# A change to a kernel

A Trainium2 kernel in Tile. Each change is traced through the code before it is run; then its result is given, and at the end why.

## The inputs

From the reference program:

~~~python
kernel_name = 'mk_adj_resnorm_d2_adj_256_068f74'
~~~

The reference program's inputs, by name, type and shape:

~~~text
x: float32 [2708, 256]
adj: float32 [2708, 2708]
L0_gnn_W1: float32 [64, 256]
L0_gnn_W2: float32 [64, 64]
L0_gnn_W3: float32 [64, 256]
L0_gnn_U1: float32 [2, 256, 256]
L0_gnn_U2: float32 [2, 256, 256]
L0_gnn_ln_g: float32 [256]
L0_gnn_ln_b: float32 [256]
L1_gnn_W: float32 [4, 256, 64]
L1_gnn_a: float32 [4, 128, 1]
~~~

## The kernel

This version passes the check below. Parts that the changes do not touch are left out, as marked.

~~~python
from contextlib import ExitStack
import concourse.bass as bass
import concourse.tile as tile
from concourse import mybir
from concourse.masks import make_identity
from concourse._compat import with_exitstack
F32 = mybir.dt.float32
BF16 = mybir.dt.bfloat16
I32 = mybir.dt.int32
AF = mybir.ActivationFunctionType
ALU = mybir.AluOpType
AX = mybir.AxisListType
PSUM = bass.MemoryType.PSUM
P = 128
TOP_P = 0.9
LN_EPS = 1e-5
NEG_SLOPE = 0.2
CHUNK = 512
CHUNKS_0, SORTED_0 = 16, 56
CHUNKS_1, SORTED_1 = 28, 48
SEGS = 7
GUESS = (-15.51493, 1.904322, -0.01908268)
STEP = (0.8376, 6.606, 0.9177, 3.68, 3.28)
JUMP = (0.665, 13.0, 0.2)
NARROW = 26.0
SPEND_BETWEEN, SPEND_1 = 7, (7, 6, 7, 7, 6, 7)
HELD, WAITING = 6, 4
LN2 = 0.6931471805599453
Z_LOW, Z_HIGH = 1e-25, 1e30
@with_exitstack
def kernel_body(
    ctx: ExitStack,
    tc: tile.TileContext,
    x: bass.AP,
    adj: bass.AP,
    adjT: bass.AP,
    w1T: bass.AP,
    w2T: bass.AP,
    w3T: bass.AP,
    u1T: bass.AP,
    u2T: bass.AP,
    ln_g: bass.AP,
    ln_b: bass.AP,
    gat_w: bass.AP,
    gat_a: bass.AP,
    out: bass.AP,
):
    nc = tc.nc
    N, D = x.shape
    DA = w1T.shape[1]
    STEPS = u1T.shape[0]
    H, _, FO = gat_w.shape
    DC = D // P
    NT = (N + P - 1) // P
    rows = [P] * 16 + [110] * 6
    assert sum(rows) == N and len(rows) == NT
    off = [sum(rows[:t]) for t in range(NT + 1)]
    chunks = [(c, min(CHUNK, N - c)) for c in range(0, N, CHUNK)]
    HT = NT // 2
    groups = []
    for t in range(NT):
        if groups and len(groups[-1]) < 4 and rows[groups[-1][0]] == rows[t]:
            groups[-1].append(t)
        else:
            groups.append([t])
    assert STEPS == 2 and DC == 2 and DA == 64 and H * FO == D
    const = ctx.enter_context(tc.tile_pool(name="const", bufs=1))
    small = ctx.enter_context(tc.tile_pool(name="small", bufs=4))
    def by_tile(dst, src, nt0=0, nt1=NT):
        t = nt0
        while t < nt1:
            u = t
            while u < nt1 and rows[u] == rows[t]:
                u += 1
            nc.sync.dma_start(
                dst[: rows[t], t - nt0 : u - nt0, :],
                src[off[t] : off[u]].rearrange("(t p) d -> p t d", p=rows[t]),
            )
            t = u
    xe = const.tile([P, NT, D + 1], F32, name="xe")
    nc.gpsimd.memset(xe[:, :, D : D + 1], 1.0)
    wx = const.tile([P, DC, D + 2 * H], F32, name="wx")
    ident = const.tile([P, P], F32, name="ident")
    make_identity(nc, ident)
    offdiag = const.tile([P, P], F32, name="offdiag")
    nc.vector.tensor_scalar(offdiag, ident, -1.0, 1.0, op0=ALU.mult, op1=ALU.add)
    minus_half = const.tile([P, 1], F32, name="minus_half")
    nc.gpsimd.memset(minus_half, -0.5)
    sb, tj, s_src = (const.tile([P, NT, H], F32, name=k) for k in ("sb", "tj", "s_src"))
    kept = ctx.enter_context(tc.tile_pool(name="kept", bufs=1, space=bass.MemoryType.DRAM))
    vd = [kept.tile([P, D], F32, name=f"v_{t}") for t in range(NT)]
    bad = const.tile([1, 1], I32, name="bad")
    g_sb = const.tile([P, D], F32, name="g_sb")
    b_sb = const.tile([P, D], F32, name="b_sb")
    nc.scalar.dma_start(g_sb, ln_g.partition_broadcast(P))
    nc.scalar.dma_start(b_sb, ln_b.partition_broadcast(P))
    LATE = 2
    x_late = const.tile([P, LATE, D], F32, name="x_late")
    engines = {nc.tensor.engine, nc.scalar.engine, nc.vector.engine, nc.gpsimd.engine}
    def load_x(dst):
        step = 4
        for t0 in range(0, NT, step):
            by_tile(dst[:, t0:, 0:D], x, t0, min(t0 + step, NT))
    def layernorm(dst, src, m):
        st = small.tile([P, 6], F32, name="ln_st")
        nc.vector.bn_stats(st[:m], src)
        mv = small.tile([P, 2], F32, name="ln_mv")
        nc.vector.bn_aggr(mv[:m], st[:m])
        ve = small.tile([P, 1], F32, name="ln_ve")
        nc.gpsimd.tensor_scalar(ve[:m], mv[:m, 1:2], LN_EPS, None, op0=ALU.add)
        rs = small.tile([P, 1], F32, name="ln_rs")
        nc.gpsimd.tensor_tensor(rs[:m], ve[:m], minus_half[:m], op=ALU.pow)
        nc.vector.tensor_scalar(
            dst, src, mv[:m, 0:1], rs[:m], op0=ALU.subtract, op1=ALU.mult
        )
    def sources(t, pool, room):
        m = rows[t]
        tp = room()
        for c in range(DC):
            nc.tensor.transpose(tp[:, c, :m], xe[:m, t, c * P : (c + 1) * P], ident[:m, :m])
        xT = pool.tile([P, DC, P], F32, name="xT")
        nc.scalar.copy(xT[:, :, :m], tp[:, 0:DC, :m])
        yield
        wp = room().rearrange("p a b -> p (a b)")
        for c in range(DC):
            nc.tensor.matmul(
                wp[:m, : D + 2 * H], xT[:, c, :m], wx[:, c, :],
                start=(c == 0), stop=(c == DC - 1),
            )
        nc.scalar.activation(sb[:m, t, :], wp[:m, D : D + H], AF.Exp)
        nc.scalar.activation(tj[:m, t, :], wp[:m, D : D + H], AF.Exp, scale=NEG_SLOPE - 1.0)
        nc.scalar.copy(s_src[:m, t, :], wp[:m, D + H : D + 2 * H])
        vt = pool.tile([P, D], F32, name="cs")
        for h in range(H):
            cols = slice(h * FO, (h + 1) * FO)
            nc.scalar.activation(
                vt[:m, cols], wp[:m, cols], AF.Copy, scale=sb[:m, t, h : h + 1]
            )
        nc.sync.dma_start(vd[t][:m], vt[:m])
    def norms(t, xt):
        m = rows[t]
        hh = xe[:m, t, 0:D]
        for last in range(2):
            st = small.tile([P, 6], F32, name="ln_st")[:m]
            mv = small.tile([P, 2], F32, name="ln_mv")[:m]
            nc.vector.bn_stats(st, hh)
            nc.vector.bn_aggr(mv, st)
            yield
            ve = small.tile([P, 1], F32, name="ln_ve")[:m]
            rs = small.tile([P, 1], F32, name="ln_rs")[:m]
            nc.gpsimd.tensor_scalar(ve, mv[:, 1:2], LN_EPS, None, op0=ALU.add)
            nc.gpsimd.tensor_tensor(rs, ve, minus_half[:m], op=ALU.pow)
            yield
            nc.vector.tensor_scalar(
                hh, hh, mv[:, 0:1], rs, op0=ALU.subtract, op1=ALU.mult
            )
            yield
            if not last:
                nc.gpsimd.tensor_mul(hh, hh, g_sb[:m])
                nc.gpsimd.tensor_add(hh, hh, b_sb[:m])
                nc.gpsimd.tensor_add(hh, hh, xt[:m])
                yield
    GT = 8
    spans = [list(range(g, min(g + GT, NT))) for g in range(0, NT, GT)]
    GW = GT * rows[0]
    assert all(rows[t] == rows[span[0]] for span in spans for t in span)
    shared = [
        kept.tile([len(span) * H, rows[span[0]]], F32, name=f"shared{g}")
        for g, span in enumerate(spans)
    ]
    line = const.tile([GT * H, P], F32, name="line")
    def share(g, tr):
        span, m = spans[g], rows[spans[g][0]]
        k = len(span) * H
        nc.tensor.transpose(
            tr[:k, 0, :m],
            s_src[:m, span[0] : span[-1] + 1, :].rearrange("p t h -> p (t h)"), ident[:m, :m],
        )
        nc.scalar.activation(line[:k, :m], tr[:k, 0, :m], AF.Exp, scale=1.0 - NEG_SLOPE)
        nc.sync.dma_start(shared[g], line[:k, :m])
    def spread(g, r):
        lines = shared[g].rearrange("(t h) m -> h t m", h=H)
        n = len(spans[g]) * rows[spans[g][0]]
        for k in range(2):
            for h in range(2):
                nc.sync.dma_start(
                    r[k][:, h, :n].rearrange("p (t m) -> p t m", t=len(spans[g])),
                    lines[2 * k + h].partition_broadcast(P),
                )
    def room(pool):
        return [
            pool.tile([P, N], F32, name="e")[:, : 2 * GW].rearrange("p (h i) -> p h i", h=2)
            for _ in range(2)
        ]
    def turned(e, m, n, pool, ps, copy):
        grp = groups[n]
        tr = ps.tile([P, 4, P], F32, name="tr")
        for q, t in enumerate(grp):
            nc.tensor.transpose(
                tr[: rows[t], q, :m], e[:m, off[t] : off[t + 1]], ident[:m, :m]
            )
        eT = pool.tile([P, 4, P], F32, name="eT")
        k = rows[grp[0]]
        copy(eT[:k, : len(grp), :m], tr[:k, : len(grp), :m])
        return eT
    def weigh(acc, ahead, m, value, turn_next, between=None):
        for n, grp in enumerate(groups):
            eT, ahead = ahead, turn_next(n + 1)
            for q, t in enumerate(grp):
                nc.tensor.matmul(
                    acc, eT[: rows[t], q, :m], value(t),
                    start=(t == 0), stop=(t == NT - 1),
                )
            if between:
                between(n)
        return ahead
    def general_layer0():
        with ExitStack() as l0:
            rowp = l0.enter_context(tc.tile_pool(name="rowp", bufs=2))
            w0 = l0.enter_context(tc.tile_pool(name="w0", bufs=1))
            w1_sb = w0.tile([P, DC, DA], F32, name="w1_sb")
            w3_sb = w0.tile([P, DC, DA], F32, name="w3_sb")
            w2_sb = w0.tile([P, DA], F32, name="w2_sb")
            u_sb = w0.tile([P, STEPS, 2, DC, D], F32, name="u_sb")
            load_x(xe)
            nc.scalar.dma_start(w1_sb, w1T.rearrange("(c p) e -> p c e", p=P))
            nc.scalar.dma_start(w3_sb, w3T.rearrange("(c p) e -> p c e", p=P))
            for s in range(STEPS):
                nc.scalar.dma_start(w2_sb[s * DA : (s + 1) * DA, :], w2T)
            for s in range(STEPS):
                for k, u in enumerate((u1T, u2T)):
                    nc.scalar.dma_start(u_sb[:, s, k], u[s].rearrange("(c p) e -> p c e", p=P))
            NB = 24
            halves = w0.tile([P, NB], F32, name="halves")
            for k in range(NB):
                nc.gpsimd.memset(halves[:, k : k + 1], 2.0 ** (-k))
            keep = l0.enter_context(tc.tile_pool(name="keep", bufs=1))
            ep = l0.enter_context(tc.tile_pool(name="ep", bufs=2))
            wk = l0.enter_context(tc.tile_pool(name="wk", bufs=1))
            tpp = l0.enter_context(tc.tile_pool(name="tpp", bufs=4))
            adjp = l0.enter_context(tc.tile_pool(name="adjp", bufs=2))
            ps_lg = l0.enter_context(tc.tile_pool(name="ps_lg", bufs=2, space=PSUM))
            ps_tr = l0.enter_context(tc.tile_pool(name="ps_tr", bufs=2, space=PSUM))
            ps_ac = l0.enter_context(tc.tile_pool(name="ps_ac", bufs=2, space=PSUM))
            ps_sm = l0.enter_context(tc.tile_pool(name="ps_sm", bufs=2, space=PSUM))
            qT = keep.tile([P, N], F32, name="qT")
            kT = keep.tile([P, N], F32, name="kT")
            xf1 = keep.tile([P, NT, D], F32, name="xf1")
            xa1 = keep.tile([P, NT, D], F32, name="xa1")
            rinv = keep.tile([P, NT], F32, name="rinv")
            def project(s, t, src):
                m = rows[t]
                lo, hi = s * DA, (s + 1) * DA
                tp = ps_sm.tile([P, DC, P], F32, name="sm")
                for c in range(DC):
                    nc.tensor.transpose(tp[:, c, :m], src[:m, c * P : (c + 1) * P], ident[:m, :m])
                xT = rowp.tile([P, DC, P], F32, name="xT")
                nc.scalar.copy(xT[:, :, :m], tp[:, :, :m])
                pj = ps_sm.tile([P, 3, P], F32, name="sm")
                for n, w in enumerate((w1_sb, w3_sb)):
                    for c in range(DC):
                        nc.tensor.matmul(
                            pj[lo:hi, n, :m], w[:, c, :], xT[:, c, :m],
                            start=(c == 0), stop=(c == DC - 1),
                        )
                h1 = rowp.tile([P, P], F32, name="h1")
                nc.scalar.copy(h1[lo:hi, :m], pj[lo:hi, 0, :m])
                nc.scalar.copy(kT[lo:hi, off[t] : off[t + 1]], pj[lo:hi, 1, :m])
                nc.tensor.matmul(
                    pj[lo:hi, 2, :m], w2_sb[lo:hi, :], h1[lo:hi, :m], start=True, stop=True
                )
                nc.scalar.copy(qT[lo:hi, off[t] : off[t + 1]], pj[lo:hi, 2, :m])
            def scores(s, t):
                m = rows[t]
                lo, hi = s * DA, (s + 1) * DA
                e = ep.tile([P, N], F32, name="e")
                for c0, w in chunks:
                    lg = ps_lg.tile([P, CHUNK], F32, name="lg")
# ... lines 279 to 283 left out
                nmx = small.tile([P, 1], F32, name="nmx")
                nc.vector.tensor_reduce(nmx[:m], e[:m], axis=AX.X, op=ALU.max, negate=True)
                z = small.tile([P, 1], F32, name="z")
                nc.scalar.activation(e[:m], e[:m], AF.Exp, bias=nmx[:m], accum_out=z[:m])
                tau = small.tile([P, 1], F32, name="tau")
                nc.vector.tensor_scalar(tau[:m], z[:m], TOP_P, None, op0=ALU.mult)
                return e, tau
            def top_p(t, e, tau):
                m = rows[t]
                cand = small.tile([P, 1], F32, name="cand")
                mass = small.tile([P, 1], F32, name="mass")
                hit = small.tile([P, 1], F32, name="hit")
                nc.vector.memset(cand, 2.0 ** (-15 + 8))
                def evaluate():
                    scr = wk.tile([P, N], F32, name="scr")
                    nc.vector.scalar_tensor_tensor(
                        scr[:m], e[:m], cand[:m], e[:m],
                        op0=ALU.is_ge, op1=ALU.mult, accum_out=mass[:m],
                    )
# ... lines 303 to 313 left out
                bits = small.tile([P, NB], F32, name="bits")
# ... lines 315 to 332 left out
                same = wk.tile([P, N], BF16, name="same")
                n_same = small.tile([P, 1], F32, name="n_same")
# ... lines 335 to 338 left out
                ntheta = small.tile([P, 1], F32, name="ntheta")
                nc.vector.tensor_scalar(ntheta[:m], theta[:m], -1.0, None, op0=ALU.mult)
                rth = small.tile([P, 1], F32, name="rth")
                nc.vector.reciprocal(rth[:m], theta[:m])
                above = small.tile([P, 1], F32, name="above")
# ... lines 344 to 346 left out
                need = small.tile([P, 1], F32, name="need")
# ... lines 348 to 350 left out
                count = wk.tile([P, N], F32, name="scr")
# ... lines 352 to 361 left out
                rden = small.tile([P, 1], F32, name="rden")
                nc.vector.reciprocal(rden[:m], mass[:m])
                return rden
            def attend(t, e, rden, cur, dst):
                m = rows[t]
                ac = ps_ac.tile([P, CHUNK], F32, name="ac")
                def turn_next(n):
                    return turned(e, m, n, tpp, ps_tr, nc.scalar.copy) if n < len(groups) else None
                weigh(ac[:m, :D], turn_next(0), m, lambda j: cur[: rows[j], j, 0:D], turn_next)
                nc.scalar.activation(dst, ac[:m, :D], AF.Copy, scale=rden[:m])
            def walk(s, t, dst):
                m = rows[t]
                blk = adjp.tile([P, NT, P], F32, name="blk")
                by_tile(blk[:, :, :m], adjT[:, off[t] : off[t + 1]])
                cur, w = (xe, D + 1) if s == 0 else (xf1, D)
                ac = ps_ac.tile([P, CHUNK], F32, name="ac")
# ... lines 378 to 383 left out
                if s == 0:
                    rsum = small.tile([P, 1], F32, name="rsum")
                    nc.vector.tensor_scalar(rsum[:m], ac[:m, D : D + 1], 1.0, None, op0=ALU.add)
                    nc.vector.reciprocal(r, rsum[:m])
                own = rowp.tile([P, D], F32, name="own")
                nc.vector.tensor_add(own[:m], ac[:m, :D], cur[:m, t, 0:D])
                nc.vector.tensor_scalar(dst, own[:m], r, None, op0=ALU.mult)
            def finish(t, xf2, xa2):
                m = rows[t]
                terms = (xf1[:m, t, :], xa1[:m, t, :], xf2[:m], xa2[:m])
                yT = rowp.tile([P, STEPS * 2 * DC, P], F32, name="yT")
                for n in range(STEPS):
                    tp = ps_sm.tile([P, 2 * DC, P], F32, name="sm")
# ... lines 397 to 403 left out
                zp = ps_ac.tile([P, CHUNK], F32, name="ac")
# ... lines 405 to 411 left out
                hh = rowp.tile([P, D], F32, name="hh")
# ... lines 413 to 420 left out
            for s in range(STEPS):
                cur = xe if s == 0 else xa1
                ahead = scores(s, 0)
                for t in range(NT):
# ... lines 425 to 430 left out
                    else:
                        xf = rowp.tile([P, D], F32, name="xf2")
                        xa = rowp.tile([P, D], F32, name="xa2")
# ... lines 434 to 440 left out
            for t in range(NT):
                for _ in sources(t, rowp, lambda: ps_tr.tile([P, 4, P], F32, name="tr")):
                    pass
    def fast_layer0(ep, adjp):
        l0 = ExitStack()
        heldp, finp, rowp, w0, keep, sortp, tpp, wk = (
            l0.enter_context(tc.tile_pool(name=name, bufs=bufs))
# ... lines 448 to 452 left out
        ps_lg, ps_wk, ps_at, ps_tr = (
            l0.enter_context(tc.tile_pool(name=name, bufs=bufs, space=PSUM))
            for name, bufs in (("ps_lg", 2), ("ps_wk", 1), ("ps_at", 1), ("ps_tr", 2))
        )
        HN = N // 2
# ... lines 458 to 461 left out
        u_sb = w0.tile([P, 2, DC, STEPS, D], F32, name="u_sb")
        wkqk = w0.tile([P, DC, 3, DA], F32, name="wkqk")
        tmp = heldp.tile([P, D], F32, name="xa1")
        w1_raw = tmp[:, 0:P].rearrange("p (c e) -> p c e", c=DC)
        w2_sb = tmp[:DA, P : P + DA]
        w1_sb = heldp.tile([P, D], F32, name="xa1")[:DA].rearrange("p (c d) -> p c d", c=DC)
# ... lines 468 to 471 left out
        xm = keep.tile([P, NT, D], F32, name="xm")
# ... lines 473 to 476 left out
        def constant(name, value, width=1, pool=w0):
            c = pool.tile([P, width], F32, name=name)
            nc.gpsimd.memset(c, value)
            return c
# ... lines 481 to 485 left out
        place = w0.tile([P, 8], F32, name="place")
# ... lines 487 to 495 left out
        wants = const.tile([P, NT, SEGS], F32, name="wants")
        haves = const.tile([P, NT, SEGS], F32, name="haves")
        nc.gpsimd.memset(wants, 0.0)
        nc.gpsimd.memset(haves, 0.0)
        ba = keep.tile([P, NT, D], F32, name="ba")
        rinv = keep.tile([P, NT], F32, name="rinv")
        qT = keep.tile([P, N], F32, name="qT")
        dram = l0.enter_context(tc.tile_pool(name="dram", bufs=1, space=bass.MemoryType.DRAM))
        c1 = [dram.tile([P, D], F32, name=f"c1_{t}") for t in range(NT)]
        c2 = [dram.tile([P, D], F32, name=f"c2_{t}") for t in range(NT)]
        c3 = {t: dram.tile([P, D], F32, name=f"c3_{t}") for t in range(NT - WAITING)}
        kT = [wk.tile([P, HN], F32, name="junk"), keep.tile([P, HN], F32, name="kT1")]
        tr = ps_tr.tile([P, 4, P], F32, name="tr")
# ... lines 509 to 511 left out
        for c in range(DC):
            tr = ps_tr.tile([P, 4, P], F32, name="tr")
# ... lines 514 to 531 left out
        def turn(src, m, tp, copy, xT=None):
            if xT is None:
                xT = rowp.tile([P, DC, P], F32, name="xT")
            for c in range(DC):
                nc.tensor.transpose(
                    tp[:, c, :m], src[:m, c * P : (c + 1) * P], ident[:m, :m]
                )
            copy(xT[:, :, :m], tp[:, 0:DC, :m])
            return xT
        def scores(s, t):
            m = rows[t]
            cols = slice(off[t], off[t + 1])
            e = ep.tile([P, N], F32, name="e")
            halves = e.rearrange("p (h n) -> p h n", h=2)
            zp = small.tile([P, 3], F32, name="zp")
            for n, (c0, w) in enumerate(pieces):
                lg = ps_lg.tile([P, 2, CHUNK], F32, name="lg")
                for h in range(2):
                    part = slice(h * DA, (h + 1) * DA)
                    nc.tensor.matmul(
                        lg[:m, h, :w], qT[part, cols], kT[s][part, c0 : c0 + w],
                        start=True, stop=True,
                    )
# ... lines 555 to 566 left out
        def new(name, m):
            return small.tile([P, 1], F32, name=name)[:m]
        def tally(t, e, rth, func, name):
            m = rows[t]
            acc = new(name, m)
            junk = wk.tile([P, HN], F32, name="junk").bitcast(BF16)
            nc.scalar.activation(
                junk[:m], e[:m], func, scale=rth, bias=minus1[:m], accum_out=acc
            )
            return acc
# ... lines 577 to 608 left out
        def bound(t, e, z, tau, rth, sign, over):
# ... lines 610 to 626 left out
            scr = wk.tile([P, N], F32, name="scr")
# ... lines 628 to 633 left out
        def candidates(s, t, src):
            m = rows[t]
            size = -(-N // parts[s])
            cand = sortp.tile([P, CHUNKS_1, 8], F32, name="cand")[:m, : parts[s]]
            for n in range(parts[s]):
                if n == parts[s] // 2:
                    yield
                nc.vector.max(cand[:, n, :], src[:m, n * size : min(N, (n + 1) * size)])
            return cand
        def settle(s, t, e, cand, tau):
# ... lines 644 to 648 left out
            work = sortp.tile([P, CHUNKS_1 * 8], F32, name="work")[:m, : parts[s] * 8]
            top = sortp.tile([P, SORTED_0], F32, name="top")[:m, :want]
# ... lines 651 to 654 left out
            sums = sortp.tile([P, SORTED_0], F32, name="sums")[:m, :want]
# ... lines 656 to 666 left out
            if s:
                yield
                need = new("need", m)
                upto = small.tile([P, SEGS], F32, name="upto")[:m]
# ... lines 671 to 684 left out
                few = sortp.tile([P, SEGS, 8], F32, name="few")[:m]
                none = sortp.tile([P, SEGS, 8], F32, name="none")[:m]
# ... lines 687 to 695 left out
                key = wk.tile([P, N], F32, name="scr")
# ... lines 697 to 706 left out
        def search(s, t):
            e, z, tau = yield from scores(s, t)
            if s:
                seen = yield from survey(t, e, z, tau)
                src, rest = bound(t, e, z, tau, *seen)
            else:
                src, rest = e, tau
            yield
            cand = yield from candidates(s, t, src)
            yield
            ready[t] = e, (yield from settle(s, t, e, cand, rest))
        def walks():
# ... lines 719 to 722 left out
            def load(s, t, j0, j1):
                m = rows[t]
                blk = adjp.tile([P, NT - HT, P], F32, name="blk")
                by_tile(blk[:, :, :m], adjT[:, off[t] : off[t + 1]], j0, j1)
                return blk
            ahead = load(*queue[0])
            for n, (s, t, j0, j1) in enumerate(queue):
# ... lines 730 to 736 left out
                if j0 == 0:
                    ac = ps_wk.tile([P, CHUNK], F32, name="walk")
                    if s and t >= NT - LATE:
                        ca = x_late[:, t - NT + LATE, :]
                    else:
                        ca = finp.tile([P, D], F32, name="ca", bufs=4)
                    if s:
                        cb = finp.tile([P, D], F32, name="cb")
                        nc.sync.dma_start(ca[:m], x[off[t] : off[t + 1], :])
                        nc.sync.dma_start(cb[:m], c2[t][:m])
                        if t in c3:
                            assert t in stored
                            held[t] = finp.tile([P, D], F32, name="cc")
# ... lines 750 to 761 left out
        def after_walk0(t, ac, ca):
            m = rows[t]
            unfinished.add(t)
            r = rinv[:m, t : t + 1]
            xf = rowp.tile([P, D + 1], F32, name="xf")
            nc.vector.tensor_add(xf[:m], ac[:m, : D + 1], xe[:m, t, :])
            nc.vector.reciprocal(r, xf[:m, D : D + 1])
            yield
            nc.gpsimd.tensor_scalar(xf[:m, :D], xf[:m, :D], r, None, op0=ALU.mult)
            nc.gpsimd.tensor_add(xm[:m, t, :], xf[:m, :D], ca[:m])
            unfinished.remove(t)
        pair = []
        def after_attention0(t, xa):
            m = rows[t]
            yield
            if t % 2 == 0:
                pair[:] = [rowp.tile([P, DC, 2 * P], F32, name="xT2", bufs=1)]
            both = pair[0]
            xT = both[:, :, m * (t % 2) : m * (t % 2 + 1)]
            tp = ps_tr.tile([P, 4, P], F32, name="tr")
            turn(xa, m, tp, nc.scalar.copy, xT)
            yield
            if t % 2:
                pj = ps_tr.tile([P, 4, P], F32, name="tr").rearrange("p a b -> p (a b)")
# ... lines 786 to 788 left out
        def terms1(t, xT):
            m = rows[t]
            cy = ps_tr.tile([P, 4, P], F32, name="tr").rearrange("p a b -> p (a b)")
            for c in range(DC):
                nc.tensor.matmul(
                    cy[:m], xT[:, c, :], u_sb[:, 0, c].rearrange("p s e -> p (s e)"),
                    start=(c == 0), stop=(c == DC - 1),
                )
            cs = rowp.tile([P, D], F32, name="cs")
            nc.scalar.copy(cs[:m], cy[:m, 0:D])
            nc.scalar.copy(xe[:m, t, 0:D], cy[:m, D : 2 * D])
            nc.gpsimd.dma_start(c1[t][:m], cs[:m])
        def terms2(t, xT):
            m = rows[t]
            cy = ps_tr.tile([P, 4, P], F32, name="tr").rearrange("p a b -> p (a b)")
            for c in range(DC):
                nc.tensor.matmul(
                    cy[:m], xT[:, c, :m], u_sb[:, 1, c].rearrange("p s e -> p (s e)"),
                    start=(c == 0), stop=(c == DC - 1),
                )
            cs = rowp.tile([P, D], F32, name="cs")
            nc.scalar.copy(cs[:m], cy[:m, 0:D])
            nc.scalar.copy(ba[:m, t, :], cy[:m, D : 2 * D])
            nc.gpsimd.dma_start(c2[t][:m], cs[:m])
        def finish(t, ac, ca, cb):
            m = rows[t]
            xt = xe[:m, t, 0:D]
            xw = rowp.tile([P, D], F32, name="xw")[:m]
            nc.vector.tensor_add(xw, ac[:m, :D], xm[:m, t, :])
            yield
            nc.scalar.activation(xw, xw, AF.Copy, scale=rinv[:m, t : t + 1])
            while t not in held:
                yield
            nc.gpsimd.tensor_add(xt, ca[:m], cb[:m])
            nc.gpsimd.tensor_add(xt, xt, xw)
            nc.gpsimd.tensor_add(xt, xt, held.pop(t)[:m])
            if t < NT - LATE:
                yield
                yield from norms(t, ca)
                yield from sources(t, rowp, lambda: ps_tr.tile([P, 4, P], F32, name="tr"))
        going, doing, unfinished, stored = [], [], set(), set()
        ready, held = {}, {}
        stream = walks()
        owed = [0]
        def advance(parts):
            for g in list(parts):
                if next(g, parts) is parts:
                    parts.remove(g)
        def slot(spend, begin=None):
            advance(going)
            if begin and begin[1] < NT:
                going.append(search(*begin))
                next(going[-1])
            advance(doing)
            owed[0] += spend
            while owed[0] > 0:
                owed[0] -= 1
                if next(stream, True):
                    break
        ahead = []
        def step(s, cur, spend):
            first = None
            for t in range(NT):
                m = rows[t]
                e, rden = ready[t]
                ac = ps_at.tile([P, CHUNK], F32, name="att")
                if s and t == NT - 2:
                    share(0, ps_tr.tile([P, 4, P], F32, name="tr"))
                if s and t == NT - 1:
                    ahead.extend(room(ep))
                    spread(0, ahead)
                def between(n):
                    last = n == len(groups) - 1
                    if last:
                        xa = heldp.tile([P, D], F32, name="xa1")
                        nc.scalar.activation(xa[:m], ac[:m, :D], AF.Copy, scale=rden)
                        if s and t in c3:
                            nc.gpsimd.dma_start(c3[t][:m], xa[:m])
                            stored.add(t)
                        elif s:
                            held[t] = xa
                        else:
                            doing.append(after_attention0(t, xa))
                    slot(spend[n], (s, t + 3) if n == len(groups) - 2 else None)
                def turn_next(n):
                    u = t + n // len(groups)
                    if u == NT:
                        return None
                    return turned(ready[u][0], rows[u], n % len(groups), tpp, ps_tr, nc.scalar.copy)
                first = weigh(
                    ac[:m, :D], first or turn_next(0), m,
                    lambda j: cur[: rows[j], j, 0:D], turn_next, between,
                )
                ready.pop(t)
        def layer1_weights():
            tmp = wk.tile([P, N], F32, name="scr")
            wg = tmp[:, 0 : DC * D].rearrange("p (c h o) -> p c h o", c=DC, h=H)
            ga = tmp[:, DC * D : DC * D + 2 * D].rearrange("p (h o) -> p h o", h=H)
            pr = tmp[:, DC * D + 2 * D : DC * D + 3 * D].rearrange("p (h o) -> p h o", h=H)
            for c in range(DC):
                nc.sync.dma_start(
                    wg[:, c], gat_w[:, c * P : (c + 1) * P, :].rearrange("h p o -> p h o")
                )
            nc.sync.dma_start(
                ga.rearrange("p h o -> p (h o)"),
                gat_a.rearrange("h o u -> (h o u)").partition_broadcast(P),
            )
            for c in range(DC):
                nc.gpsimd.tensor_copy(wx[:, c, 0:D], wg[:, c].rearrange("p h o -> p (h o)"))
                for k in range(2):
                    lo = FO * (1 - k)
                    nc.vector.tensor_mul(pr, wg[:, c], ga[:, :, lo : lo + FO])
                    nc.vector.tensor_reduce(
                        wx[:, c, D + k * H : D + (k + 1) * H], pr, axis=AX.X, op=ALU.add
                    )
        x_turned = ba.rearrange("p t d -> p (t d)")[:, : DC * N].rearrange(
            "p (c n) -> p c n", c=DC
        )
        for grp in groups:
            k = rows[grp[0]]
            w, c0 = k * len(grp), off[grp[0]]
            tp = ps_lg.tile([P, 2, CHUNK], F32, name="lg")
            for c in range(DC):
                for q, t in enumerate(grp):
                    nc.tensor.transpose(
                        tp[:, c, q * k : (q + 1) * k], xm[:k, t, c * P : (c + 1) * P],
                        ident[:k, :k],
                    )
            xT = x_turned[:, :, c0 : c0 + w]
            nc.scalar.copy(xT[:, 0, :], tp[:, 0, :w])
            nc.vector.tensor_copy(xT[:, 1, :], tp[:, 1, :w])
            pj = ps_lg.tile([P, 2, CHUNK], F32, name="lg")[:, 0]
            project(0, c0, w, pj, xT, nc.scalar.copy, nc.vector.tensor_copy)
        with tc.manual_schedule(engines=engines):
            for n in range(10):
                slot(0, (0, n // 4) if n in (0, 4, 9) else None)
                for t in range(n * NT // 10, (n + 1) * NT // 10):
                    terms1(t, x_turned[:, :, off[t] : off[t + 1]])
            layer1_weights()
            step(0, xm, [0] * len(groups))
            while doing:
                slot(SPEND_BETWEEN)
            for t in range(3):
                for n in range(6):
                    slot(SPEND_BETWEEN, None if n else (1, t))
                    if (t, n) == (2, 2):
                        break
            step(1, ba, SPEND_1)
            owed[0] = 0
            while doing:
                slot(NT)
        def verdict(pt):
            good = small.tile([P, 2, NT], F32, name="good")
            for s, r in enumerate(sorted_):
                z, nxt, most, above, left = facts[s]
                ok, more = good[:, s, :], small.tile([P, NT], F32, name="more")
                nc.vector.tensor_tensor(ok, most, nxt, op=ALU.is_le)
                nc.vector.scalar_tensor_tensor(
                    ok, nxt, 0.0, ok, op0=ALU.is_gt, op1=ALU.mult
                )
                if s:
                    nc.vector.tensor_tensor(wants, wants, haves, op=ALU.min)
                    nc.vector.tensor_reduce(more, wants, axis=AX.X, op=ALU.max)
                    nc.vector.scalar_tensor_tensor(
                        ok, more, 8.0, ok, op0=ALU.is_le, op1=ALU.mult
                    )
                    nc.vector.tensor_tensor(more, most, nxt, op=ALU.is_equal)
                    nc.vector.tensor_add(above, above, left)
                    nc.vector.tensor_scalar(above, above, float(r), None, op0=ALU.is_lt)
                    nc.vector.tensor_mul(more, more, above)
                    nc.vector.scalar_tensor_tensor(
                        ok, more, 0.0, ok, op0=ALU.is_equal, op1=ALU.mult
                    )
                    nc.vector.scalar_tensor_tensor(
                        ok, left, float(r), ok, op0=ALU.is_lt, op1=ALU.mult
                    )
                else:
                    nc.vector.tensor_add(more, above, left)
                    nc.vector.scalar_tensor_tensor(
                        ok, more, float(r), ok, op0=ALU.is_equal, op1=ALU.mult
                    )
                nc.vector.scalar_tensor_tensor(
                    ok, z, Z_LOW, ok, op0=ALU.is_gt, op1=ALU.mult
                )
                nc.vector.scalar_tensor_tensor(
                    ok, z, Z_HIGH, ok, op0=ALU.is_lt, op1=ALU.mult
                )
            total = small.tile([P, 1], F32, name="total")
            nc.vector.tensor_reduce(
                total, good.rearrange("p s t -> p (s t)"), axis=AX.X, op=ALU.add
            )
            nc.tensor.matmul(pt, total, ones, start=True, stop=True)
            nc.vector.tensor_scalar(
                bad, pt, -1.0, float(2 * NT * P), op0=ALU.mult, op1=ALU.add
            )
        l0.close()
        return ahead, verdict
    def layer1(ep, adjp, r=None, verdict=None):
        l1 = ExitStack()
        pp, rp, pj, keep = (
            l1.enter_context(tc.tile_pool(name=name, bufs=bufs))
            for name, bufs in (("pp", 2), ("rp", 1), ("pj", 2), ("keep1", 1))
        )
        ps_u = l1.enter_context(tc.tile_pool(name="ps_u", bufs=2, space=PSUM))
        ps_v = l1.enter_context(tc.tile_pool(name="ps_v", bufs=1, space=PSUM))
        first = list(range(GT, NT - 2)) + list(range(GT)) + [NT - 2, NT - 1]
        v = {}
        for t in reversed(first):
            v[t] = keep.tile([P, H, FO], F32, name=f"v{t}")
        def aux():
            return ps_u.tile([P, H, P], F32, name="aux")
        def neighbours(g, j):
            k = rows[j]
            i0, i1 = off[spans[g][0]], off[spans[g][-1] + 1]
            bar = adjp.tile([P, NT - HT, P], F32, name="blk")
            bar = bar.rearrange("p t d -> p (t d)")[:k, : i1 - i0]
            nc.sync.dma_start(bar, adjT[off[j] : off[j + 1], i0:i1])
            nc.scalar.activation(bar, bar, AF.Sign)
            if j in spans[g]:
                own = bar[:, off[j] - i0 : off[j + 1] - i0]
                nc.gpsimd.tensor_mul(own, own, offdiag[:k, :k])
                nc.gpsimd.tensor_add(own, own, ident[:k, :k])
            nc.scalar.activation(bar, bar, AF.Square)
            return bar
        def settle(g, t, val, den, u, last):
            m = rows[t]
            cols = slice(off[t] - off[spans[g][0]], off[t + 1] - off[spans[g][0]])
            for q in range(2):
                nc.tensor.transpose(u[:m, q, :], val[:, q, cols], ident)
            nc.tensor.transpose(u[:m, 2, :], den[:, cols], ident)
            rden = small.tile([P, H], F32, name="rden")
            nc.vector.reciprocal(
                rden[:m], u[:m, 2, :].rearrange("p (h o) -> p h o", h=H)[:, :, 0]
            )
            res = pp.tile([P, H, FO], F32, name="res", bufs=3)
            sums = u[:m, 0:2, :].rearrange("p q (h o) -> p (q h) o", h=2)
            if last:
                nc.vector.tensor_tensor(
                    res[:m], sums, rden[:m].unsqueeze(2).to_broadcast([m, H, FO]), op=ALU.mult
                )
            else:
                for h in range(H):
                    nc.scalar.activation(
                        res[:m, h, :], sums[:, h, :], AF.Copy, scale=rden[:m, h : h + 1]
                    )
            yield
            flat = res[:m].rearrange("p h o -> p (h o)")
            nc.gpsimd.tensor_add(flat, flat, xe[:m, t, 0:D])
            yield
            st = small.tile([P, 6], F32, name="ln_st")[:m]
            mv = small.tile([P, 2], F32, name="ln_mv")[:m]
            nc.vector.bn_stats(st, flat)
            nc.vector.bn_aggr(mv, st)
            ve = small.tile([P, 1], F32, name="ln_ve")[:m]
            rs = small.tile([P, 1], F32, name="ln_rs")[:m]
            nc.gpsimd.tensor_scalar(ve, mv[:, 1:2], LN_EPS, None, op0=ALU.add)
            nc.gpsimd.tensor_tensor(rs, ve, minus_half[:m], op=ALU.pow)
            yield
            o = pp.tile([P, D], F32, name="o")[:m]
            nc.vector.tensor_scalar(
                o, flat, mv[:, 0:1], rs, op0=ALU.subtract, op1=ALU.mult
            )
            nc.sync.dma_start(out[off[t] : off[t + 1], :], o)
        if r is None:
            share(0, aux())
            r = room(ep)
            spread(0, r)
        order = [
            (g, n, j) for g in range(len(spans))
            for n, j in enumerate(range(NT) if g else first)
        ]
        cuts = []
        for span in spans:
            gw = off[span[-1] + 1] - off[span[0]]
            cuts.append([(c, min(CHUNK, gw - c)) for c in range(0, gw, CHUNK)])
        targets, masks, probs, acc = {0: r}, {}, {}, {}
        def mask(n):
            if n < len(order):
                g, _, j = order[n]
                if g == 0:
                    nc.sync.dma_start(
                        v[j][: rows[j]].rearrange("p h o -> p (h o)"), vd[j][: rows[j]]
                    )
                masks[n] = neighbours(g, j)
        def weights(n):
            if n < len(order):
                g, _, j = order[n]
                k, gw = rows[j], off[spans[g][-1] + 1] - off[spans[g][0]]
                probs[n] = [pj.tile([P, GW], F32, name=f"pt{h}") for h in range(H)]
                bar = masks.pop(n)
                for h, pt in enumerate(probs[n]):
                    nc.vector.scalar_tensor_tensor(
                        pt[:k, :gw], targets[g][h // 2][:k, h % 2, :gw], tj[:k, j, h : h + 1],
                        bar, op0=ALU.max, op1=ALU.mult,
                    )
        def values(n, heads):
            g, at, j = order[n]
            k, at = rows[j], dict(start=(at == 0), stop=(at == NT - 1), skip_group_check=True)
            for c, (c0, w) in enumerate(cuts[g]):
                for h in heads:
                    q = h % 2
                    nc.tensor.matmul(
                        acc[h // 2][c][q * FO : (q + 1) * FO, :w],
                        v[j][:k, h, :], probs[n][h][:k, c0 : c0 + w], **at,
                    )
        def denominators(n):
            g, at, j = order[n]
            k, at = rows[j], dict(start=(at == 0), stop=(at == NT - 1), skip_group_check=True)
            for c, (c0, w) in enumerate(cuts[g]):
                for h in range(H):
                    nc.tensor.matmul(
                        acc[2][c][h * 32 : (h + 1) * 32, :w],
                        sb[:k, j, h : h + 1].to_broadcast([k, 32]),
                        probs[n][h][:k, c0 : c0 + w], **at,
                    )
            del probs[n]
        def prepared(t):
            yield from norms(t, x_late[:, t - NT + LATE, :])
            yield from sources(t, pp, aux)
        late = [prepared(t) for t in range(NT - LATE, NT)] if verdict else []
        rest, running = [], []
        mask(0)
        mask(1)
        weights(0)
        for n, (g, i, j) in enumerate(order):
            span = spans[g]
            mask(n + 2)
            for part in list(late):
                if next(part, late) is late:
                    late.remove(part)
            for part in list(running):
                if next(part, running) is running:
                    running.remove(part)
            if rest and i >= 2 and i % 2 == 0:
                running.append(settle(*rest.pop(0)[:4], aux(), False))
                next(running[-1])
            if i == NT // 2 and g + 1 < len(spans):
                share(g + 1, aux())
                if g % 2:
                    targets[g + 1] = room(ep)
                else:
                    targets[g + 1] = [rp.tile([P, 2, GW], F32, name=f"r{q}") for q in range(2)]
                spread(g + 1, targets[g + 1])
            if i == 0:
                acc = [
                    [ps_v.tile([P, CHUNK], F32, name=f"acc{k}_{c}") for c in range(len(cuts[g]))]
                    for k in range(3)
                ]
            weights(n + 1)
            last = i == NT - 1
            if last:
                val = pp.tile([P, 2, GW], F32, name="val")
                den = pp.tile([P, GW], F32, name="den")
            for k in range(2):
                values(n, (2 * k, 2 * k + 1))
                if last:
                    for c, (c0, w) in enumerate(cuts[g]):
                        copy = nc.scalar.copy if c == 0 else nc.vector.tensor_copy
                        copy(val[:, k, c0 : c0 + w], acc[k][c][:, :w])
            denominators(n)
            if last:
                for c, (c0, w) in enumerate(cuts[g]):
                    copy = nc.scalar.copy if c == 0 else nc.vector.tensor_copy
                    copy(den[:, c0 : c0 + w], acc[2][c][:, :w])
                assert not rest and not late
                rest = [(g, t, val, den) for t in span]
            if verdict and (g, i) == (1, 3 * NT // 4 + 1):
                verdict(aux()[0:1, 0, 0:1])
        homes = [ps_v.tile([P, CHUNK], F32, name=f"acc{k}_{c}") for k in range(2) for c in range(2)]
        while rest or running:
            for part in list(running):
                if next(part, running) is running:
                    running.remove(part)
            if rest:
                u = homes.pop(0).rearrange("p (h m) -> p h m", h=H) if homes else aux()
                running.append(settle(*rest.pop(0), u, True))
                next(running[-1])
        l1.close()
    with ExitStack() as both:
        adjp = both.enter_context(tc.tile_pool(name="adjp", bufs=3))
        ep = both.enter_context(tc.tile_pool(name="ep", bufs=3))
        left = fast_layer0(ep, adjp)
        with tc.manual_schedule(engines=engines):
            layer1(ep, adjp, *left)
    flag = nc.values_load(bad[0:1, 0:1])
    with tc.If(flag > 0):
        general_layer0()
        with ExitStack() as again:
            adjp = again.enter_context(tc.tile_pool(name="adjp", bufs=3))
            ep = again.enter_context(tc.tile_pool(name="ep", bufs=3))
            layer1(ep, adjp)
_ARGS = [
    ("x", "x", None),
    ("adj", "adj", None),
    ("adjT", "adj", (1, 0)),
    ("w1T", "L0_gnn_W1", (1, 0)),
    ("w2T", "L0_gnn_W2", (1, 0)),
    ("w3T", "L0_gnn_W3", (1, 0)),
    ("u1T", "L0_gnn_U1", (0, 2, 1)),
    ("u2T", "L0_gnn_U2", (0, 2, 1)),
    ("ln_g", "L0_gnn_ln_g", None),
    ("ln_b", "L0_gnn_ln_b", None),
    ("gat_w", "L1_gnn_W", None),
    ("gat_a", "L1_gnn_a", None),
]
_OUT = ((2708, 256), "float32")
def kernel(**inputs):
    import numpy as _np
    import concourse.bacc as _bacc
    import concourse.tile as _tile
    from concourse import mybir as _mybir
    from concourse.bass_utils import run_bass_kernel_spmd as _run
    nc = _bacc.Bacc("TRN2", target_bir_lowering=False, num_devices=1)
    arrays, args = {}, []
    for name, source, order in _ARGS:
        a = _np.asarray(inputs[source])
        a = _np.ascontiguousarray(a if order is None else a.transpose(order))
        arrays[f"in_{name}_dram"] = a
        args.append(
            nc.dram_tensor(
                f"in_{name}_dram", a.shape, _mybir.dt.from_np(a.dtype), kind="ExternalInput"
            ).ap()
        )
    shape, dtype = _OUT
    dt = _mybir.dt.from_np(_np.dtype(dtype))
    args.append(nc.dram_tensor("out_0_dram", shape, dt, kind="ExternalOutput").ap())
    with _tile.TileContext(nc) as tc:
        kernel_body(tc, *args)
    r = _run(nc, [arrays], core_ids=[0])
    return r.results[0]["out_0_dram"]
~~~

## The check

Each version is built for the chip and then run in the instruction-level simulator with its race detector on. The run must end, and the outputs must be finite and agree with the reference within bounds. A version can fail by a data race, a semaphore race, a deadlock, NaN or inf, wrong values, a read of memory that it has not written, or a refusal by the build. The simulator fills memory that was never written with NaN and refuses most reads of bytes that still belong to an earlier tile. Tile gives a tile its slot at its first write; tiles of one tag take their slots in the order in which the code first writes them, while other ready work may be reordered; a deadlock over slots is found when the kernel is built.

## Change 1, to the kernel above

~~~diff
--- before.py
+++ after.py
@@ -94,7 +94,7 @@
     b_sb = const.tile([P, D], F32, name="b_sb")
     nc.scalar.dma_start(g_sb, ln_g.partition_broadcast(P))
     nc.scalar.dma_start(b_sb, ln_b.partition_broadcast(P))
-    LATE = 2
+    LATE = 4
     x_late = const.tile([P, LATE, D], F32, name="x_late")
     engines = {nc.tensor.engine, nc.scalar.engine, nc.vector.engine, nc.gpsimd.engine}
     def load_x(dst):
@@ -991,7 +991,7 @@
         )
         ps_u = l1.enter_context(tc.tile_pool(name="ps_u", bufs=2, space=PSUM))
         ps_v = l1.enter_context(tc.tile_pool(name="ps_v", bufs=1, space=PSUM))
-        first = list(range(GT, NT - 2)) + list(range(GT)) + [NT - 2, NT - 1]
+        first = list(range(GT, NT - LATE)) + list(range(GT)) + list(range(NT - LATE, NT))
         v = {}
         for t in reversed(first):
             v[t] = keep.tile([P, H, FO], F32, name=f"v{t}")
~~~

### Trace

1. Hunk 1: `LATE = 2` becomes 4. It resizes `x_late` to [128, 4, 256] F32 (4096 bytes per partition instead of 2048, const pool). It moves the branch `t >= NT - LATE` in `walks`, the branch `t < NT - LATE` in `finish`, and the list `late` with the index `t - NT + LATE`. Hunk 2: `first` in `layer1` is written with `LATE`, which touches the order of the source tiles and of the `v{t}` tiles.

2. Sizes: 16 tiles of 128 rows and 6 of 110 give N = 2708 and NT = 22. The late tiles are now 18, 19, 20, 21; they were 20 and 21. The index `t - NT + LATE` runs 0..3, inside `x_late`. Who fills those slices before `norms` reads them? In `walks`, `ca = x_late[:, t - NT + LATE, :]` followed by `nc.sync.dma_start(ca[:m], x[off[t] : off[t + 1], :])`; the same condition covers all four. Closed. Lines of `walks` are left out, but not these.

3. Space grows by 2 KiB per partition. Pool bufs of `fast_layer0` are in omitted lines, so the total cannot be formed.

4. Hunk 2: `first` = 8..17, 0..7, 18..21, which is 10 + 8 + 4 = 22 entries, each tile once. Is `vd[18]` stored before it is loaded? Tile 18 sits at position 18 of group 0, and `mask(n + 2)` loads it at n = 16. A generator `prepared(t)` has 4 + 3 yields in `norms` and one in `sources`, so the ninth `next` finishes it, at n = 8. The store is traced before the load; `tj` and `sb` too. `assert not rest and not late` at i = 21 holds.

5. `share(0, ...)` at t = NT - 2 reads `s_src` of tiles 0..7, which `finish` still prepares. Tiles 16..21 are shared while g = 1, after n = 8. Closed.

6. Four generators now run in lockstep: `for part in list(late): if next(part, late) is late`. Do the `small` tags hold? `ln_st`, `ln_mv`, `ln_ve`, `ln_rs` have four slots. At n = 0 four `ln_mv` are written; their last read is the `tensor_scalar` at n = 2, and the second set begins at n = 4. An exact fit. `settle` does not run until group 1. Closed.

7. Now `sources(t, pp, aux)`. `room()` is `ps_u.tile([P, H, P], F32, name="aux")` with bufs = 2; `xT = pool.tile([P, DC, P], F32, name="xT")` comes from `pp` with bufs = 2. The generator writes `xT` by `nc.scalar.copy(xT[:, :, :m], tp[:, 0:DC, :m])`, then yields; the matmuls that read `xT` come in the next call. Can four `xT` be open over one yield?

8. By hand, n = 7 (eighth call). Tile 18: tp18 takes aux slot A, is copied to xT18 (xT slot 0). Tile 19: tp19 in B, xT19 in slot 1. Tile 20: tp20 takes A once xT18's copy has read it; the transposes run. The copy into xT20 needs an xT slot: slot 0 is freed only after the matmuls of wp18, slot 1 after those of wp19; both are traced at n = 8. Tile 21: tp21 takes B; its copy waits likewise.

9. Could wp18 run first and free slot 0? Its `wp = room()` is the fifth aux tile, first written after tp20 and tp21. It needs A or B. A is released by the copy of tp20 into xT20, which waits for wp18's matmuls; B by the copy of tp21 into xT21, which waits for wp19's matmuls, later still. Thus wp18 waits for xT20's copy, and xT20's copy waits for wp18. First writes within a tag follow code order, so no reordering opens this, and `tc.manual_schedule` keeps the code's order besides. With two generators the two `xT` fitted and the cycle was absent: tp20, tp21 were both copied, then wp20 took a freed bank.

10. Does anything avoid the lockstep? `late` starts all generators at n = 0, the yields of `norms` depend only on `last`, and `verdict` is passed on the fast path. Other `aux` users (`share` at i = 11, `settle`) come later than n = 7. Nothing staggers them. The general path has `late = []` and is untouched.

11. Weighing: tile indices, DRAM order and `small` slots close. The 2 KiB of SBUF stays open only as an unformable total. The cycle over the `xT` and `aux` slots is certain on every schedule; the build should find it as a deadlock.

Verdict before the run: it deadlocks (chance of passing: 5 in 100).

### Result

The version deadlocked.

~~~text
DeadlockException: Deadlock detected!
Tile xT_11017 (needed by I-11018, InstTensorCopy from kernel.py::122) is waiting for a slot of tag 'xT' (without tag= or offset=, a tile's tag is its name) of pool 'pp' (bufs=2); all of that tag's slots are held by xT_11007, xT_11012.
Tile aux_11055 (needed by I-11056, InstMatmult from kernel.py::126) is waiting for a slot of tag 'aux' (without tag= or offset=, a tile's tag is its name) of pool 'ps_u' (bufs=2); all of that tag's slots are held by aux_11014, aux_11019.
Tile blk_11190 (needed by I-11191, InstDMACopy from kernel.py::1005) is waiting for a slot of tag 'blk' (without tag= or offset=, a tile's tag is its name) of pool 'adjp' (bufs=3); all of that tag's slots are held by blk_11049, blk_11128, blk_11159.
If the tiles on a line above must be live at the same time, raise bufs= for their tag or give some of them another tag.
  line 1215, in kernel: with _tile.TileContext(nc) as tc:
~~~

## Trying a fix

Steps 7 to 9 found it: xT_11017 is tile 20's, behind xT_11007 and xT_11012 of tiles 18 and 19; aux_11055 is wp18, behind aux_11014 and aux_11019, tp20 and tp21. Staggering pairs keeps it to at most two generators that hold an xT over the yield, and needs no extra space.

~~~diff
--- before.py
+++ after.py
@@ -1114,5 +1114,5 @@
             span = spans[g]
             mask(n + 2)
-            for part in list(late):
+            for part in late[: 2 * (n + 1)]:
                 if next(part, late) is late:
                     late.remove(part)
~~~

Tiles 20 and 21 start at n = 1. At n = 8 wp18 and wp19 release both xT slots before tp20 and tp21 are copied; the second pair ends at n = 9, before mask loads tile 20 at n = 18. The four small slots suffice, and share comes at n = 11. Still open are the 2 KiB for x_late, whose total cannot be formed, and any fault that the deadlock hid. Chance of passing: 85 in 100.

The patched version passed the check.

The pass confirms that staggering the pairs removes the cycle, and that the 2 KiB for `x_late` fits in the build; the patched version was not run on a chip. The patch cures the fault. It gives up the start of tiles 20 and 21 beside 18 and 19, one trip later now, and keeps `LATE = 4`. Hunk 2 passed only together with `LATE = 4`; with `LATE = 2` it gives the same `first` as before. The general path has `late = []` and needs no mending.

## Why change 1 failed

What decides is that first writes within a tag follow the code's order, a rule that the stated check gives. A later tile's `tp` and `xT` therefore cannot step aside for an earlier tile's `wp`, whose matmuls alone free an `xT`. Before the change `LATE = 2` protected these lines: no more than two generators were open over the yield, one for each `xT` slot.

On a chip. The build stops while the instructions are being ordered, so no program exists and nothing reaches a chip.

The trace in hindsight. The verdict was right, and for the real cause. Steps 7, 8 and 9, on which it rests, hold. Step 10's remark that the general path "is untouched" is too broad: it holds for the lockstep, but hunk 2 also changes the order of `first` in the `layer1` that the general path calls.

Step 9's remark that `tc.manual_schedule` "keeps the code's order besides" rests on a guess about the builder; the slot argument does not need it. Step 3 left the 2 KiB of growth open because of left-out lines; the patched version keeps `LATE = 4`, so the space suffices there. Its pass also agrees with the closings of steps 2, 4 and 5, though in it tiles 20 and 21 finish at n = 9, not n = 8. Step 6's fit of four lockstep generators in four `small` slots was not run to its end.

To carry over. When a change raises the number of generators advanced in lockstep, count per tag the tiles each keeps open over a yield against `bufs`, and check whether the next call needs a slot of another tag that the later generators already hold.
